# A change to a kernel

A Trainium2 kernel in raw Bass. Each change is traced through the code before it is run; then its result is given, and at the end why.

## The inputs

From the reference program:

~~~python
kernel_name = 'mk_flamingo_gated_d2_seqx_r8_4375a6'
~~~

The reference program's inputs, by name, type and shape:

~~~text
x: float32 [16, 56, 128]
ctx_1024: float32 [16, 1500, 128]
mask_BxS2_bf0: bool [16, 1500]
g_xattn: float32 [2]
g_ffn: float32 [2]
L0_xattn_Wq: float32 [128, 1024]
L0_xattn_Wkv: float32 [128, 2048]
L0_xattn_Wout: float32 [1024, 128]
L0_xattn_bout: float32 [128]
L0_ffn_gate_w: float32 [8, 128]
L0_ffn_gate_b: float32 [8]
L0_ffn_w1: float32 [8, 128, 128]
L0_ffn_b1: float32 [8, 128]
L0_ffn_w2: float32 [8, 128, 128]
L0_ffn_b2: float32 [8, 128]
L0_ffn_w3: float32 [8, 128, 128]
L0_ffn_b3: float32 [8, 128]
L1_xattn_Wq: float32 [128, 128]
L1_xattn_bq: float32 [128]
L1_xattn_Wkv: float32 [128, 256]
L1_xattn_bkv: float32 [256]
L1_xattn_Wout: float32 [128, 128]
L1_xattn_bout: float32 [128]
L1_ffn_P_w: float32 [64, 128]
L1_ffn_U1: float32 [12, 64]
L1_ffn_U2: float32 [12, 64]
L1_ffn_U3: float32 [12, 64]
L1_ffn_W1: float32 [12, 128, 128]
L1_ffn_W2: float32 [12, 128, 128]
L1_ffn_b2: float32 [12, 128]
~~~

## The kernel

This version passes the check below. Parts that the changes do not touch are left out, as marked.

~~~python
from contextlib import ExitStack
import concourse.bass as bass
from concourse import mybir
F32 = mybir.dt.float32
F32R = mybir.dt.float32r
BF16 = mybir.dt.bfloat16
U8 = mybir.dt.uint8
ALU = mybir.AluOpType
ACT = mybir.ActivationFunctionType
AX = mybir.AxisListType.X
P = 128
B, SQ, SK, D = 16, 56, 1500, 128
TOK = B * SQ
NT = TOK // P
HALVES = ((0, 4), (4, 3))
H = 16
DH0 = 64
DH1 = D // H
EPS = 1e-5
BIG = 1e30
KPQ = -(-SK // SQ)
LASTQ = SK - (KPQ - 1) * SQ
QG = 8
NG = SQ // QG
GK = QG * KPQ
CK = GK // 2
UNITS = ((0, 2), (2, 2), (4, 2), (6, 1))
NU = len(UNITS)
SLOTS = 2
AHEAD = 4
KT = 12
SKP = KT * P
HG = 4
GH = H // HG
GROWS = GH * DH1
MASK_ROW = 3 * GROWS
MAX_ROW = MASK_ROW + 1
QCOLS = GH * SQ
PAIRS = H // 2
PQ = 2 * SQ
KC = 3
VH = DH1 + 1
VW = 160
PGROUPS = ((0, 3, 0, 0), (3, 3, 32, 0), (6, 3, 64, 0), (9, 3, 96, 0), (12, 2, 0, 3 * SQ), (14, 2, 32, 3 * SQ))
PBLOCKS = 5
PROWS = (P, P, P, 64, 64)
SCALE1 = float(DH1) ** -0.5
E0, E1 = 8, 12
TOPK1 = 3
PADDR = 64
MIX_TILES = ((0, 1), (2, 3), (4, 5, 6))
MIX = [(t, e4) for tiles in MIX_TILES for e4 in range(E1 // 4) for t in tiles]
def raw(ap):
    return ap.bitcast(F32)
def build(nc, a, out):
    ctx = ExitStack()
    with ctx:
        def sem(name):
            return ctx.enter_context(nc.semaphore(name))
        def sb(name, shape, dt=F32, scope=ctx):
            return scope.enter_context(nc.sbuf_tensor(name, shape, dt))
        bank = [ctx.enter_context(nc.psum_tensor(f"bank{i}", [P, 512], F32)) for i in range(4)]
        wide = [ctx.enter_context(nc.psum_tensor(f"wide{i}", [P, 2, 512], F32)) for i in range(2)]
        PS = [bank[0][:, :], bank[1][:, :], bank[2][:, :], bank[3][:, :],
              wide[0][:, 0, :], wide[0][:, 1, :], wide[1][:, 0, :], wide[1][:, 1, :]]
        x = sb("x", [P, NT, D])
        xn = sb("xn", [P, NT, D])
# ... lines 68 to 96 left out
        G = sb("G", [P, H, D], scope=one)
        M = sb("M", [P, H, D], scope=one)
# ... lines 99 to 141 left out
        V = [sb(f"V{s}", [P, KT, VW], scope=two) for s in range(SLOTS)]
# ... lines 143 to 147 left out
        two.close()
        four = ExitStack()
        f1 = sb("f1", [P, E1, D], scope=four)
        f2 = sb("f2", [P, E1, D], scope=four)
        pwT = sb("pwT", [P, PADDR], scope=four)
        uT = sb("uT", [PADDR, 3 * E1], scope=four)
        fb2 = sb("fb2", [E1, D], scope=four)
        xaT = sb("xaT", [PADDR, TOK], scope=four)
        z = sb("z", [P, NT * 3, E1], scope=four)
        zl = sb("zl", [P, NT * 3, E1], scope=four)
        ez = sb("ez", [P, NT * 3, E1], scope=four)
        sel = sb("sel", [P, NT * 3, E1], scope=four)
        pk = sb("pk", [P, NT * 3, E1], scope=four)
        C = sb("C", [P, NT * 3, E1], scope=four)
        top1 = sb("top1", [P, NT * 3], scope=four)
        top2 = sb("top2", [P, NT * 3], scope=four)
        c3T = sb("c3T", [E1, TOK], scope=four)
        y1 = sb("y1", [P, NT, D], scope=four)
        hg = sb("hg", [P, NT, D], scope=four)
        hT = sb("hT", [P, TOK], scope=four)
        y2 = sb("y2", [P, NT, D], scope=four)
        four.close()
        x_loaded = sem("x_loaded")
        qk_loaded, vo_loaded = sem("qk_loaded"), sem("vo_loaded")
        small_loaded = sem("small_loaded")
        ffn0_loaded = sem("ffn0_loaded")
        ffn1_loaded = sem("ffn1_loaded")
        ctxT_loaded = [sem(f"ctxT_loaded{s}") for s in range(SLOTS)]
        ctxn_loaded = [sem(f"ctxn_loaded{s}") for s in range(SLOTS)]
        v_step = sem("v_step")
        pool_done = sem("pool_done")
        const_done = sem("const_done")
        var_done = sem("var_done")
# ... lines 181 to 204 left out
        k_done, k1_kept, k2_kept = sem("k_done"), sem("k1_kept"), sem("k2_kept")
        v_done, v_kept = sem("v_done"), sem("v_kept")
        kst_loaded = [[sem(f"kst_loaded{s}_{c}") for c in range(KC)] for s in range(SLOTS)]
        qs_done, qm_done = sem("qs_done"), sem("qm_done")
        kones_done, vones_done = sem("kones_done"), sem("vones_done")
        m1_done, m1_kept = sem("m1_done"), sem("m1_kept")
        negm_done, negmT_done = sem("negm_done"), sem("negmT_done")
        c_loaded = [sem(f"c_loaded{s}") for s in range(SLOTS)]
        st_done, exp1_done = sem("st_done"), sem("exp1_done")
        pv_done, pv_bank_free = sem("pv_done"), sem("pv_bank_free")
        sums_done, rden_done, heads_done, oT_done = sem("sums_done"), sem("rden_done"), sem("heads_done"), sem("oT_done")
        xa_done, xa_kept = sem("xa_done"), sem("xa_kept")
        z_done, zsub_done, ez_done = sem("z_done"), sem("zsub_done"), sem("ez_done")
        C_done, c3T_done, c3T_kept = sem("C_done"), sem("c3T_done"), sem("c3T_kept")
        fb_done, fb_kept = sem("fb_done"), sem("fb_kept")
        mix_done, mix_added = sem("mix_done"), sem("mix_added")
        hg_done, hT_done, hT_kept = sem("hg_done"), sem("hT_done"), sem("hT_kept")
        out_done = sem("out_done")
        NUNITS = B * NU
        NTILES = B * KT
        NM = PAIRS * KC
        KDMA = 4
        MIXB = (PS[4], PS[5], PS[6], PS[7], PS[2], PS[3])
        def last_add(m):
            which, n = divmod(m, len(MIX))
            t, e4 = MIX[n]
            tiles = next(tiles for tiles in MIX_TILES if t in tiles)
            before = sum(len(other) for other in MIX_TILES if other[0] < tiles[0])
            return (which * NT + before) * E1 + (4 * e4 + 3) * len(tiles) + tiles.index(t) + 1
        mask_rows = nc.dram_tensor("mask_rows", (B, SKP), F32).ap()
        k12_rows = nc.dram_tensor("k12_rows", (B, P, 2, SKP), F32).ap()
        MB, MB3 = (PS[1], PS[2]), (PS[1], PS[2], PS[0])
        block = ctx.enter_context(nc.Block())
        @block.sync
        def _(sp):
            for name, t in (("wq0", wq0), ("wk0", wk0)):
                sp.dma_start(t[:, :, :], a[name]).then_inc(qk_loaded, 16)
            sp.dma_start(x[:, :, :], a["x"]).then_inc(x_loaded, 16)
            for name, t in (("wv0", wv0), ("wo0", wo0)):
                sp.dma_start(t[:, :, :], a[name]).then_inc(vo_loaded, 16)
            sp.dma_start(ident[:, :], a["ident"]).then_inc(x_loaded, 16)
            sp.dma_start(mask8[:, :], a["mask"]).then_inc(mask_loaded, 16)
            for s in range(SLOTS):
                sp.dma_start(ctxT[s][:, :], a["ctxT"][s]).then_inc(ctxT_loaded[s], 16)
# ... lines 249 to 268 left out
            def stack_keys(b, s, c):
                cols = slice(c * 512, (c + 1) * 512)
                sp.dma_start(raw(kstack[s][MASK_ROW:MASK_ROW + 1, :, cols]),
                             mask_rows[bass.ds(b, 1), cols].unsqueeze(1).to_broadcast([1, HG, 512])).then_inc(kst_loaded[s][c], 16)
                sp.wait_ge(k12_stored[c], (b + 1) * 16)
                for part, src in enumerate((0, 0, 1)):
                    sp.dma_start(raw(kstack[s][part * GROWS:(part + 1) * GROWS, :, cols]),
                                 k12_rows[bass.ds(b, 1), :, src, cols].rearrange("o (g r) n -> r (o g) n", r=GROWS)).then_inc(kst_loaded[s][c], 16)
            def load_max(b, s):
                sp.wait_ge(negmT_done, b + 1)
                dst = qs[s][MAX_ROW:MAX_ROW + 1, :, :, :].rearrange("o g (k h) q -> o (g k) (h q)", k=2)
                for r in range(4):
                    n = min(32, PQ - 32 * r)
                    sp.dma_start(raw(dst[:, :, 32 * r:32 * r + n]), negmT[32 * r:32 * r + PAIRS, 0:n]).then_inc(c_loaded[s], 16)
            sp.wait_ge(mask_stored, 16)
            for s in range(SLOTS):
# ... lines 285 to 290 left out
            def sample(i, s, last):
                b = i * SLOTS + s
                if not (last or (s == 1 and type(b) is int)):
                    sp.wait_ge(v_done, (b + 2) * KC)
                    sp.dma_start(ctxT[1 - s][:, :], a["ctxT"][bass.ds(b + 3, 1)].rearrange("o p n -> (o p) n")).then_inc(ctxT_loaded[1 - s], 16)
                for c in range(KC):
                    if c == 1 and not (last and s == 1):
                        load_max(b + 1, 1 - s)
                    if not last:
                        sp.wait_ge(st_done, b * KT + 4 * (c + 1))
                        stack_keys(b + SLOTS, s, c)
# ... lines 302 to 311 left out
            for n, tiles in enumerate(MIX_TILES):
                sp.wait_ge(x_new, 3 * 2 + n + 1)
                sp.dma_start(out[:, tiles[0]:tiles[-1] + 1, :], x[:, tiles[0]:tiles[-1] + 1, :]).then_inc(out_done, 16)
            sp.wait_ge(out_done, 16 * len(MIX_TILES))
        def keep_v(copy, engine, b, s, c, psum):
            engine.wait_ge(v_done, b * KC + c + 1)
            copy(V[s][:, 4 * c:4 * c + 4, 0:H * VH].rearrange("p t (h e) -> p t h e", e=VH)[:, :, :, 0:DH1],
                 psum.rearrange("p (t h e) -> p t h e", t=4, e=DH1)).then_inc(v_kept, 1)
        @block.gpsimd
        def _(pool):
            for s in range(SLOTS):
                for m, buf in enumerate((qs[s], qm[s])):
                    nc.gpsimd.memset(buf[MASK_ROW:P, :, :, :].bitcast(F32), 0.0).then_inc(pool_done, 1)
                    pool.wait_ge(pool_done, 4 * s + 2 * m + 1)
                    nc.gpsimd.memset(buf[MASK_ROW:MASK_ROW + 1, :, :, :].bitcast(F32), 1.0).then_inc(pool_done, 1)
            for s in range(SLOTS):
                pool.wait_ge(pool_done, 4 * SLOTS + s)
                nc.gpsimd.memset(p0T[s][:, :, :, :], 0.0).then_inc(pool_done, 1)
            pool.wait_ge(pool_done, 5 * SLOTS)
            nc.gpsimd.iota(order_0[:, :, :], [[0, NT], [-1, E0]], base=E0, channel_multiplier=0,
                           allow_small_or_imprecise_dtypes=True).then_inc(order_done, 1)
            nc.gpsimd.iota(order_1[:, :, :], [[0, NT * 3], [-1, E1]], base=E1, channel_multiplier=0,
                           allow_small_or_imprecise_dtypes=True).then_inc(order_done, 1)
            for e in range(2):
                pool.wait_ge(qk_kept[e], H // 2)
            for s in range(SLOTS):
                nc.gpsimd.tensor_copy(qslot[s][:, :], qk[:, s * SQ * H:(s + 1) * SQ * H]).then_inc(qslot_done, 1)
            for e in range(2):
                pool.wait_ge(qk_kept[e], H)
            with pool.Fori(0, B // SLOTS - 1) as i:
                for s in range(SLOTS):
                    b = i * SLOTS + s
                    pool.wait_ge(s0_done, (b + 1) * NU)
                    nc.gpsimd.tensor_copy(qslot[s][:, :], qk[:, bass.ds((b + SLOTS) * (SQ * H), SQ * H)]).then_inc(qslot_done, 1)
            def store_keys(b, c):
                cols = slice(c * 512, (c + 1) * 512)
                pool.wait_ge(k2_kept, b * KC + c + 1)
                pool.dma_start(k12_rows[bass.ds(b, 1), :, :, cols].rearrange("o p k n -> (o p) k n"),
                               raw(k12[:, :, cols])).then_inc(k12_stored[c], 16)
            pool.wait_ge(x_new, 2)
            for s in range(SLOTS):
                nc.gpsimd.memset(kstack[s][MASK_ROW:P, :, :].bitcast(F32), 1.0).then_inc(kones_done, 1)
                pool.wait_ge(kones_done, s + 1)
                nc.gpsimd.memset(V[s][:, :, 0:H * VH].rearrange("p t (h e) -> p t h e", e=VH)[:, :, :, DH1:VH], 1.0).then_inc(vones_done, 1)
                pool.wait_ge(vones_done, 2 * s + 1)
                nc.gpsimd.memset(V[s][:, :, H * VH:VW], 1.0).then_inc(vones_done, 1)
                pool.wait_ge(vones_done, 2 * s + 2)
            for b in range(SLOTS):
                for c in range(KC):
                    store_keys(b, c)
            def expand(dst, b, signal):
                src = q96[:, :, bass.ds(b * SQ, SQ)].bitcast(F32)
                nc.gpsimd.tensor_tensor(dst[0:MASK_ROW, :, :, :], src.unsqueeze(2).to_broadcast([MASK_ROW, HG, GH, SQ]),
                                        own_head[:, :].unsqueeze(1).unsqueeze(3).to_broadcast([MASK_ROW, HG, GH, SQ]),
                                        ALU.mult).then_inc(signal, 1)
            pool.wait_ge(small_loaded, 192)
            pool.wait_ge(q1_kept, HG)
            pool.wait_ge(q2_kept, HG)
            expand(qm[0], 0, qm_done)
            expand(qs[0], 0, qs_done)
            expand(qm[1], 1, qm_done)
            pool.wait_ge(q1_kept, 2 * HG)
            pool.wait_ge(q2_kept, 2 * HG)
            with pool.Fori(0, B // SLOTS - 1) as i:
                for s in range(SLOTS):
                    b = i * SLOTS + s
                    store_keys(b + SLOTS, 0)
                    expand(qs[1 - s], b + 1, qs_done)
                    expand(qm[s], b + SLOTS, qm_done)
                    for c in range(1, KC):
                        store_keys(b + SLOTS, c)
            pool.wait_ge(st_done, (B - SLOTS) * KT)
            expand(qs[1], B - 1, qs_done)
        @block.tensor
        def _(pe):
            def transpose_x(n):
                for j, (t0, nt) in enumerate(HALVES):
                    pe.wait_ge(xn_done, 2 * n + j + 1)
                    for t in range(nt):
                        mm = pe.transpose(PS[4 + j][:, t * P:(t + 1) * P], xn[:, t0 + t, :], ident[:, :])
                    mm.then_inc(xnT_done, 1)
            def add_row(psum, row, n, stop=True):
                return pe.matmul(psum, ones_row[:, :], row, start=False, stop=stop)
            pe.wait_ge(qk_loaded, 32)
            for j in range(4):
                for h in range(4):
                    mm = pe.matmul(PS[j][:, h * D:(h + 1) * D], wq0[:, 4 * j + h, :], wk0[:, 4 * j + h, :], start=True, stop=True)
                mm.then_inc(g_done, 1)
            pe.wait_ge(vo_loaded, 32)
# ... lines 401 to 410 left out
            for n in range(2 * H):
                half, h = divmod(n, H)
                if n >= 4:
                    pe.wait_ge(qk_kept[n % 2], n // 2 - 1)
                pe.matmul(PS[n % 4][:, 0:448], G[:, h, :], xT[:, half * 448:(half + 1) * 448], start=True, stop=True).then_inc(qk_done, 1)
            def scores0(par, u, s):
                first, cnt = UNITS[u]
                for g in range(cnt):
                    grp = first + g
                    i0 = grp * QG
                    kind = 0 if i0 + QG <= LASTQ else (1 if i0 < LASTQ else 2)
                    dst = PS[par][:, g * 256:g * 256 + GK]
                    keys = ctxT[s][:, 0:KPQ * SQ].rearrange("p (t i) -> p i t", i=SQ)[:, i0:i0 + QG, :]
                    pe.matmul(dst, qslot[s][:, i0 * H:(i0 + QG) * H], keys, start=True, stop=False)
                    mm = pe.matmul(dst, pick[:, :], blockm[:, kind, :], start=False, stop=True)
                mm.then_inc(s0_done, 1)
            def transposes0(u, par):
                first, cnt = UNITS[u]
                for g in range(cnt):
                    mm = pe.transpose(PS[2 + par][0:CK, g * P:(g + 1) * P], own[par][:, g, :], ident[:, :])
                mm.then_inc(p0T_done, 1)
            def values0(u, par, s):
                first, cnt = UNITS[u]
                for g in range(cnt):
                    for c in range(2):
                        mm = pe.matmul(PS[4 + 2 * par][:, g * P:(g + 1) * P], ctxn[s][:, 2 * (first + g) + c, :],
                                       p0T[par][:, g, c, :], start=(c == 0), stop=(c == 1))
                mm.then_inc(ac_done, 1)
            def next_sample(s, nxt):
                pe.wait_ge(ctxT_loaded[s], 16 * (nxt + 1))
                pe.wait_ge(qslot_done, nxt * SLOTS + s + 1)
# ... lines 442 to 491 left out
            def width(s):
                return HALVES[s % 2][0] * P, HALVES[s % 2][1] * P
            def layer1(s):
                t0, w = width(s)
                if s >= 2:
                    pe.wait_ge(l1_kept, s - 1)
                pe.matmul(PS[s % 2][:, 0:w], w1[:, s // 2, :], xT[:, t0:t0 + w], start=True, stop=True).then_inc(l1_done, 1)
            def layer2(s):
                t0, w = width(s)
                pe.wait_ge(l1_kept, s + 1)
                if s >= 2:
                    pe.wait_ge(l2_kept, s - 1)
                pe.matmul(PS[2 + s % 2][:, 0:w], w2[:, s // 2, :], h1[s % 2][:, 0:w], start=True, stop=True).then_inc(l2_done, 1)
            def layer3(s):
                t0, w = width(s)
                pe.wait_ge(l2_kept, s + 1)
                if s >= 2:
                    pe.wait_ge(l3_kept, s - 1)
                for t in range(w // P):
                    mm = pe.matmul(PS[4 + s % 2][:, t * P:(t + 1) * P], h2[s % 2][:, t * P:(t + 1) * P], w3[:, s // 2, :], start=True, stop=True)
                mm.then_inc(l3_done, 1)
            def keys(b, s, c, psum):
                if c == 0:
                    if not (type(b) is int and b == 0):
                        pe.wait_ge(v_kept, b * KC)
                else:
                    pe.wait_ge(k2_kept, b * KC + c)
                pe.matmul(psum, wk1[:, :], ctxT[s][:, c * 512:(c + 1) * 512], start=True, stop=True).then_inc(k_done, 1)
            def values(b, s, c, psum):
                if c == 0:
                    pe.wait_ge(k2_kept, (b + 1) * KC)
                else:
                    pe.wait_ge(v_kept, b * KC + c)
                for t in range(4):
                    mm = pe.matmul(psum[:, t * P:(t + 1) * P], ctxT[s][:, (4 * c + t) * P:(4 * c + t + 1) * P], wv1[:, :], start=True, stop=True)
                mm.then_inc(v_done, 1)
            NS = 2 * E0
# ... lines 529 to 563 left out
            PVB = PS[3]
            def maximum(b, s, n, m, first=None):
# ... lines 566 to 578 left out
                pe.matmul(psum[0:PQ, :], q, kstack[s][0:MAX_ROW, pair // 2, c * 512:(c + 1) * 512],
                          start=True, stop=True).then_inc(m1_done, 1)
            def pick_rows(which, j, psum):
                t0, nt = HALVES[j]
                for c in range(PBLOCKS):
                    mm = pe.matmul(psum[:, 0:nt * P], pick_out[0:PROWS[c], which, c, :], pv[0:PROWS[c], c, t0 * P:(t0 + nt) * P],
                                   start=(c == 0), stop=(c == PBLOCKS - 1))
                return mm
            def scores1(s, t):
                for g in range(HG):
                    mm = pe.matmul(wide[t % 2][:, g // 2, (g % 2) * QCOLS:(g % 2 + 1) * QCOLS],
                                   kstack[s][:, g, t * P:(t + 1) * P], qs[s][:, g, :, :], start=True, stop=True)
                mm.then_inc(st_done, 1)
            def values1(s, t):
                p = p1[t % 3][:, :, :].rearrange("p a c -> p (a c)")
                for g, (head, cnt, row, col) in enumerate(PGROUPS):
                    mm = pe.matmul(PVB[row:row + 32, col:col + cnt * SQ], V[s][:, t, VH * head:VH * head + 32],
                                   p[:, head * SQ:(head + cnt) * SQ],
                                   start=(t == 0 and g < 4), stop=(t == KT - 1), skip_group_check=True)
                mm.then_inc(pv_done, 1)
# ... lines 599 to 607 left out
            def body1(i, last):
                for s in range(SLOTS):
                    b = i * SLOTS + s
                    final = last and s == 1
                    for t in range(KT):
# ... lines 613 to 627 left out
                        if not last:
# ... lines 629 to 632 left out
                            if t in (7, 9, 10):
                                values(b + SLOTS, s, (7, 9, 10).index(t), PS[0])
                        if t + 2 == KT and not final:
                            pe.wait_ge(c_loaded[1 - s], 64 * (i + s + 1))
                            pe.wait_ge(qs_done, b + 2)
# ... lines 638 to 650 left out
            pick_rows(0, 1, PS[1]).then_inc(heads_done, 1)
            for j, (t0, nt) in enumerate(HALVES):
                pe.wait_ge(oT_done, j + 1)
                for t in range(nt):
                    dst = PS[2 + j][:, t * P:(t + 1) * P]
                    pe.matmul(dst, oT[:, (t0 + t) * P:(t0 + t + 1) * P], wo1[:, :], start=True, stop=False)
                    mm = add_row(dst, rows[:, D:2 * D], D)
                mm.then_inc(o_done, 1)
            transpose_x(3)
            pe.wait_ge(xT_done, 8)
            pe.wait_ge(ffn1_loaded, 80)
            pe.wait_ge(x_new, 6)
            for j in range(2):
                pe.matmul(PS[2 + j][0:PADDR, 0:448], pwT[:, :], xT[:, j * 448:(j + 1) * 448], start=True, stop=True).then_inc(xa_done, 1)
            pe.wait_ge(xa_kept, 2)
            for t in range(NT):
                mm = pe.matmul(PS[2][:, t * 3 * E1:(t + 1) * 3 * E1], xaT[:, t * P:(t + 1) * P], uT[:, :], start=True, stop=True)
            mm.then_inc(z_done, 1)
            def mixture(which, group, src, w):
                for n, (t, e4) in enumerate(MIX):
                    if t not in MIX_TILES[group]:
                        continue
                    m = which * len(MIX) + n
                    if m >= len(MIXB):
                        pe.wait_ge(mix_added, last_add(m - len(MIXB)))
                    elif m == 4:
                        pe.wait_ge(zsub_done, 1)
                    pe.matmul(MIXB[m % len(MIXB)], src[:, t * P:(t + 1) * P],
                              w[:, 4 * e4:4 * e4 + 4, :].rearrange("p e d -> p (e d)"), start=True, stop=True).then_inc(mix_done, 1)
            def turn_hidden(group):
                tiles = MIX_TILES[group]
                pe.wait_ge(hg_done, group + 1)
                if group >= 2:
                    pe.wait_ge(hT_kept, group - 1)
                for i, t in enumerate(tiles):
                    mm = pe.transpose(PS[group % 2][:, i * P:(i + 1) * P], hg[:, t, :], ident[:, :])
                mm.then_inc(hT_done, 1)
            mixture(0, 0, xT, f1)
            pe.wait_ge(C_done, 1)
            for j, (t0, nt) in enumerate(HALVES):
                for t in range(nt):
                    mm = pe.transpose(PS[j][0:E1, t * P:(t + 1) * P], C[:, 3 * (t0 + t) + 2, :], ident[:, :])
                mm.then_inc(c3T_done, 1)
            pe.wait_ge(c3T_kept, 2)
            for j, (t0, nt) in enumerate(HALVES):
                for t in range(nt):
                    mm = pe.matmul(PS[j][:, t * P:(t + 1) * P], c3T[:, (t0 + t) * P:(t0 + t + 1) * P], fb2[:, :], start=True, stop=True)
                mm.then_inc(fb_done, 1)
            mixture(0, 1, xT, f1)
            mixture(0, 2, xT, f1)
            pe.wait_ge(fb_kept, 2)
            turn_hidden(0)
            turn_hidden(1)
            pe.wait_ge(hT_kept, 1)
            mixture(1, 0, hT, f2)
            turn_hidden(2)
            pe.wait_ge(hT_kept, 3)
            mixture(1, 1, hT, f2)
            mixture(1, 2, hT, f2)
        @block.scalar
        def _(act):
            def norm_parts(n):
                for j, (t0, nt) in enumerate(HALVES):
                    act.wait_ge(var_done, 2 * n + j + 1)
                    nc.scalar.activation(sd[:, t0:t0 + nt], mv[:, t0:t0 + nt, 1], ACT.Sqrt, bias=eps[:, 0:1]).then_inc(sd_done, 1)
                act.wait_ge(xnT_done, 2 * n + 1)
                nc.scalar.copy(xT[:, 0:512], PS[4]).then_inc(xT_done, 1)
            for j in range(4):
                act.wait_ge(g_done, j + 1)
                nc.scalar.mul(G[:, 4 * j:4 * j + 4, :].rearrange("p h d -> p (h d)"), PS[j], DH0 ** -0.5).then_inc(g_kept, 1)
            norm_parts(0)
            act.wait_ge(small_loaded, 192)
            nc.scalar.activation(tg[:, 0:2], gates[:, 0:2], ACT.Tanh).then_inc(ac_bank_free, 1)
            nc.scalar.activation(tg[:, 2:4], gates[:, 2:4], ACT.Tanh).then_inc(ac_bank_free, 1)
            qk_t = qk[:, :].rearrange("p (t h) -> p h t", h=H)
            act.wait_ge(mask_stored, 16)
            for n in range(0, 2 * H, 2):
                half, h = divmod(n, H)
                act.wait_ge(qk_done, n + 1)
                nc.scalar.copy(qk_t[:, h, half * 448:(half + 1) * 448], PS[n % 4][:, 0:448]).then_inc(qk_kept[0], 1)
            def exp0(u, par, n):
                first, cnt = UNITS[u]
                act.wait_ge(max0_done, n + 1)
                for g in range(cnt):
                    ins = nc.scalar.activation(p0[par][:, g, :], PS[par][:, g * 256:g * 256 + GK], ACT.Exp,
                                               bias=nmax0[:, par, g:g + 1], accum_out=psum0[:, par, g:g + 1])
                ins.then_inc(exp0_done, 1)
            def body0(i, last):
                for k in range(SLOTS * NU):
                    n = i * (SLOTS * NU) + k
                    if not (last and k + AHEAD >= SLOTS * NU):
                        act.wait_ge(norm0_done, n + 3)
                        exp0((k + AHEAD) % NU, (k + AHEAD) % 2, n + AHEAD)
                    act.wait_ge(ac_done, n + 1)
                    first, cnt = UNITS[k % NU]
                    start = (i * SLOTS + k // NU) * (SQ * H) + first * P
                    nc.scalar.copy(qk[:, bass.ds(start, cnt * P)], PS[4 + 2 * (k % 2)][:, 0:cnt * P]).then_inc(ac_bank_free, 1)
            exp0(0, 0, 0)
            exp0(1, 1, 1)
            act.wait_ge(norm0_done, 1)
            exp0(2, 0, 2)
            act.wait_ge(norm0_done, 2)
            exp0(3, 1, 3)
            with act.Fori(0, B // SLOTS - 1) as i:
                body0(i, False)
            body0(B // SLOTS - 1, True)
            norm_parts(1)
            act.wait_ge(gate_sub, 1)
            nc.scalar.activation(left[:, :, :], probs[:, :, :], ACT.Exp).then_inc(gate_exp, 1)
            def relu1(s):
                w = HALVES[s % 2][1] * P
                act.wait_ge(l1_done, s + 1)
                if s >= 2:
                    act.wait_ge(l2_done, s - 1)
                nc.scalar.activation(h1[s % 2][:, 0:w], PS[s % 2][:, 0:w], ACT.Relu, bias=b12[:, 0, s // 2:s // 2 + 1]).then_inc(l1_kept, 1)
            def relu2(s):
                w = HALVES[s % 2][1] * P
                act.wait_ge(l2_done, s + 1)
                if s >= 2:
                    act.wait_ge(l3_done, s - 1)
                nc.scalar.activation(h2[s % 2][:, 0:w], PS[2 + s % 2][:, 0:w], ACT.Relu, bias=b12[:, 1, s // 2:s // 2 + 1]).then_inc(l2_kept, 1)
            def keep_k1(b, c, psum):
                act.wait_ge(k_done, b * KC + c + 1)
                if not (type(b) is int and b == 0):
                    act.wait_ge(k12_stored[c], b * 16)
                nc.scalar.activation(k12[:, 0, c * 512:(c + 1) * 512], psum, ACT.Identity, bias=bcol[:, 0:1]).then_inc(k1_kept, 1)
            NS = 2 * E0
# ... lines 778 to 788 left out
            for m in range(2 * HG):
                j, g = divmod(m, HG)
                act.wait_ge(q_done, m + 1)
                nc.scalar.activation(q96[:, g, j * 448:(j + 1) * 448], PS[m % 4][0:MASK_ROW, 0:448], ACT.Identity, bias=bq1[:, g:g + 1]).then_inc(q1_kept, 1)
            def body1(i, last):
                for s in range(SLOTS):
                    b = i * SLOTS + s
                    for t in range(KT):
                        act.wait_ge(st_done, b * KT + t + 1)
                        nc.scalar.activation(p1[t % 3][:, :, :], wide[t % 2][:, :, 0:2 * QCOLS], ACT.Exp, scale=SCALE1).then_inc(exp1_done, 1)
                        if not last and t in (3, 5, 7):
                            keep_k1(b + SLOTS, (t - 3) // 2, PS[0])
                        if not last and t in (9, 11):
                            keep_v(nc.scalar.copy, act, b + SLOTS, s, (t - 9) // 2, PS[0])
            with act.Fori(0, B // SLOTS - 1) as i:
                body1(i, False)
            body1(B // SLOTS - 1, True)
            norm_parts(3)
            for j in range(2):
                act.wait_ge(xa_done, j + 1)
                nc.scalar.copy(xaT[:, j * 448:(j + 1) * 448], PS[2 + j][0:PADDR, 0:448]).then_inc(xa_kept, 1)
            act.wait_ge(zsub_done, 1)
            nc.scalar.activation(ez[:, :, :], zl[:, :, :], ACT.Exp).then_inc(ez_done, 1)
            for j, (t0, nt) in enumerate(HALVES):
                act.wait_ge(c3T_done, j + 1)
                nc.scalar.copy(c3T[:, t0 * P:(t0 + nt) * P], PS[j][0:E1, 0:nt * P]).then_inc(c3T_kept, 1)
            for j, (t0, nt) in enumerate(HALVES):
                act.wait_ge(fb_done, j + 1)
                nc.scalar.copy(y2[:, t0:t0 + nt, :].rearrange("p t d -> p (t d)"), PS[j][:, 0:nt * P]).then_inc(fb_kept, 1)
            for group, tiles in enumerate(MIX_TILES):
                act.wait_ge(mix_added, last_add(MIX.index((tiles[-1], E1 // 4 - 1))))
                part = slice(tiles[0], tiles[-1] + 1)
                nc.scalar.activation(hg[:, part, :], y1[:, part, :], ACT.Gelu).then_inc(hg_done, 1)
                act.wait_ge(hT_done, group + 1)
                nc.scalar.copy(hT[:, tiles[0] * P:(tiles[-1] + 1) * P], PS[group % 2][:, 0:len(tiles) * P]).then_inc(hT_kept, 1)
        @block.vector
        def _(dve):
            steps = [0]
            def link(ins):
                steps[0] += 1
                ins.then_inc(v_step, 1)
                dve.wait_ge(v_step, steps[0])
            def layernorm(n, update=None):
                for j, (t0, nt) in enumerate(HALVES):
                    tiles = range(t0, t0 + nt)
                    if update is not None:
                        update(j).then_inc(x_new, 1)
                        dve.wait_ge(x_new, 2 * n + j - 1)
                    for t in tiles:
                        ins = nc.vector.bn_stats(stats[:, t, :], x[:, t, :])
                    link(ins)
                    for t in tiles:
                        ins = nc.vector.bn_aggr(mv[:, t, :], stats[:, t, :])
                    ins.then_inc(var_done, 1)
                    dve.wait_ge(sd_done, 2 * n + j + 1)
                    link(nc.vector.reciprocal(rstd[:, t0:t0 + nt], sd[:, t0:t0 + nt]))
                    for t in tiles:
                        ins = nc.vector.tensor_scalar(xn[:, t, :], x[:, t, :], mv[:, t, 0:1], rstd[:, t:t + 1], ALU.subtract, ALU.mult)
                    ins.then_inc(xn_done, 1)
            def keep_xT(n):
                dve.wait_ge(xnT_done, 2 * n + 2)
                nc.vector.tensor_copy(xT[:, 512:TOK], PS[5][:, 0:TOK - 512]).then_inc(xT_done, 1)
            def add_gated(src, j, gate):
                t0, nt = HALVES[j]
                part = x[:, t0:t0 + nt, :].rearrange("p t d -> p (t d)")
                return nc.vector.scalar_tensor_tensor(out=part, in0=src, scalar=tg[:, gate:gate + 1], in1=part,
                                                      op0=ALU.mult, op1=ALU.add)
            def bc(ap, n):
                return ap.unsqueeze(2).to_broadcast([P, ap.shape[1], n])
            link(nc.vector.memset(eps[:, :], EPS))
            nc.vector.memset(ones_row[:, :], 1.0)
# ... lines 860 to 877 left out
            def max0(u, par, n):
                cnt = UNITS[u][1]
                dve.wait_ge(s0_done, n + 1)
                nc.vector.tensor_reduce(nmax0[:, par, 0:cnt], PS[par].rearrange("p (g k) -> p g k", g=2)[:, 0:cnt, 0:GK],
                                        AX, ALU.max, negate=True).then_inc(max0_done, 1)
            def norm0(u, par, n):
                cnt = UNITS[u][1]
                dve.wait_ge(exp0_done, n + 1)
                nc.vector.reciprocal(rsum0[:, par, 0:cnt], psum0[:, par, 0:cnt]).then_inc(recip0_done, 1)
                dve.wait_ge(recip0_done, n + 1)
                for c in range(2):
                    half = slice(64 * c, 64 * c + 64)
                    ins = nc.vector.tensor_tensor(own[par][half, 0:cnt, :], p0[par][half, 0:cnt, c * CK:(c + 1) * CK],
                                                  rsum0[half, par, 0:cnt].unsqueeze(2).to_broadcast([64, cnt, CK]), ALU.mult)
                ins.then_inc(norm0_done, 1)
            def keep_p0T(u, par, n):
                cnt = UNITS[u][1]
                dve.wait_ge(p0T_done, n + 1)
                for c in range(2):
                    half = slice(64 * c, 64 * c + 64)
                    ins = nc.vector.tensor_copy(p0T[par][:, 0:cnt, c, half],
                                                PS[2 + par][0:CK, 0:cnt * P].rearrange("p (g q) -> p g q", g=cnt)[:, :, half])
                ins.then_inc(p0T_kept, 1)
            def body0(i, last):
                for k in range(SLOTS * NU):
                    n = i * (SLOTS * NU) + k
                    keep_p0T(k % NU, k % 2, n)
                    if not (last and k + AHEAD >= SLOTS * NU):
                        max0((k + AHEAD) % NU, (k + AHEAD) % 2, n + AHEAD)
                    if not (last and k + 3 >= SLOTS * NU):
                        dve.wait_ge(p0T_done, n + 2)
                        norm0((k + 3) % NU, (k + 3) % 2, n + 3)
# ... lines 910 to 922 left out
            def add_attention0(j):
                dve.wait_ge(o_done, j + 1)
                return add_gated(PS[j][:, 0:HALVES[j][1] * P], j, 0)
# ... lines 926 to 936 left out
            def first_largest(vals, pick_, top, n, order):
                link(nc.vector.tensor_reduce(top, vals, AX, ALU.max))
                link(nc.vector.tensor_tensor(pick_, vals, bc(top, n), ALU.is_equal))
                link(nc.vector.tensor_tensor(pick_, pick_, order, ALU.mult))
                link(nc.vector.tensor_reduce(top, pick_, AX, ALU.max))
                link(nc.vector.tensor_tensor(pick_, pick_, bc(top, n), ALU.is_equal))
# ... lines 943 to 948 left out
            link(nc.vector.tensor_tensor(pick0[:, :, :], pick0[:, :, :], probs[:, :, 1:2].to_broadcast([P, NT, E0]), ALU.mult))
            nc.vector.tensor_tensor(cw[:, :, :], cw[:, :, :], pick0[:, :, :], ALU.add).then_inc(cw_done, 1)
            for j, (t0, nt) in enumerate(HALVES):
                dve.wait_ge(cwT_done, j + 1)
# ... lines 953 to 957 left out
            def keep_k2(b, c, psum):
                dve.wait_ge(k1_kept, b * KC + c + 1)
                cols = slice(c * 512, (c + 1) * 512)
                nc.vector.scalar_tensor_tensor(out=k12[:, 1, cols], in0=psum, scalar=bcol[:, 0:1], in1=k12[:, 0, cols].bitcast(F32),
                                               op0=ALU.add, op1=ALU.subtract).then_inc(k2_kept, 1)
            for s in range(2 * E0):
                t0, nt = HALVES[s % 2]
# ... lines 965 to 980 left out
            def add_experts0(j):
                t0, nt = HALVES[j]
                dve.wait_ge(l3_kept, 2 * E0 - 1 + j)
                return add_gated(acc0[:, t0:t0 + nt, :].rearrange("p t d -> p (t d)"), j, 1)
# ... lines 985 to 988 left out
            for m in range(2 * HG):
# ... lines 990 to 992 left out
                nc.vector.scalar_tensor_tensor(out=part, in0=PS[m % 4][GROWS:2 * GROWS, 0:448], scalar=bq1[GROWS:2 * GROWS, g:g + 1],
                                               in1=part.bitcast(F32), op0=ALU.add, op1=ALU.subtract).then_inc(q2_kept, 1)
            def keep_max(b, m, first=None):
                c, pair = divmod(m, PAIRS)
                dve.wait_ge(m1_done, b * NM + m + 1)
                psum = MB[m % 2] if first is None else MB3[first % 3]
                nc.vector.tensor_reduce(mx3[:, pair, c:c + 1], psum[0:PQ, :], AX, ALU.max).then_inc(m1_kept, 1)
            def turn_max(b):
                dve.wait_ge(m1_kept, (b + 1) * NM)
                nc.vector.tensor_reduce(negm[0:PQ, 0:PAIRS].bitcast(F32R), mx3[:, :, :], AX, ALU.max, negate=True).then_inc(negm_done, 1)
                dve.wait_ge(negm_done, b + 1)
                nc.vector.transpose(negmT[:, :], negm[:, :]).then_inc(negmT_done, 1)
            def keep_pv(b):
                dve.wait_ge(pv_done, (b + 1) * KT)
                toks = bass.ds(b * SQ, SQ)
                nc.vector.tensor_copy(pv[:, 0:3, toks], PS[3][:, 0:3 * SQ].rearrange("p (c q) -> p c q", c=3))
                nc.vector.tensor_copy(pv[0:64, 3:5, toks], PS[3][0:64, 3 * SQ:5 * SQ].rearrange("p (c q) -> p c q", c=2)).then_inc(pv_bank_free, 1)
            def invert_sums(j, psum):
                t0, nt = HALVES[j]
                dve.wait_ge(sums_done, j + 1)
                nc.vector.reciprocal(rden[:, t0 * P:(t0 + nt) * P], psum[:, 0:nt * P]).then_inc(rden_done, 1)
            def divide(j, psum):
                t0, nt = HALVES[j]
                toks = slice(t0 * P, (t0 + nt) * P)
                dve.wait_ge(heads_done, j + 1)
                dve.wait_ge(rden_done, j + 1)
                link(nc.vector.tensor_tensor(oT[:, toks], psum[:, 0:nt * P], rden[:, toks], ALU.mult))
                nc.vector.tensor_scalar(oT[:, toks], oT[:, toks], bcol[:, 1:2], None, ALU.add).then_inc(oT_done, 1)
            for m in range(NM):
                keep_max(0, m, first=m)
# ... lines 1023 to 1025 left out
            def body1(i, last):
                for s in range(SLOTS):
                    b = i * SLOTS + s
                    final = last and s == 1
                    for t in range(KT):
                        for m in (2 * t, 2 * t + 1):
# ... lines 1032 to 1035 left out
                            if m % 2 == 0:
                                if not last and t in (2, 4, 6):
                                    keep_k2(b + SLOTS, (t - 2) // 2, PS[0])
                                if t == KT - 1:
                                    keep_pv(b)
                        if t == KT - 5 and not final:
                            turn_max(b + 1)
                        if final and t == 3:
                            invert_sums(0, PS[0])
                        if final and t == 6:
                            divide(0, PS[0])
                    if not last:
                        keep_v(nc.vector.tensor_copy, dve, b + SLOTS, s, 2, PS[0])
            with dve.Fori(0, B // SLOTS - 1) as i:
# ... lines 1050 to 1053 left out
            def add_attention1(j):
                dve.wait_ge(o_done, 2 + j + 1)
                return add_gated(PS[2 + j][:, 0:HALVES[j][1] * P], j, 2)
            layernorm(3, add_attention1)
            keep_xT(3)
            dve.wait_ge(z_done, 1)
            link(nc.vector.tensor_copy(z[:, :, :].rearrange("p a e -> p (a e)"), PS[2][:, 0:NT * 3 * E1]))
            link(nc.vector.tensor_reduce(top2[:, :], z[:, :, :], AX, ALU.max))
            nc.vector.tensor_tensor(zl[:, :, :], z[:, :, :], bc(top2[:, :], E1), ALU.subtract).then_inc(zsub_done, 1)
            for k in range(TOPK1):
                first_largest(z[:, :, :], pk[:, :, :], top1[:, :], E1, order_1[:, :, :])
                if k == 0:
                    link(nc.vector.tensor_copy(sel[:, :, :], pk[:, :, :]))
                else:
                    link(nc.vector.tensor_tensor(sel[:, :, :], sel[:, :, :], pk[:, :, :], ALU.add))
                if k < TOPK1 - 1:
                    link(nc.vector.scalar_tensor_tensor(out=z[:, :, :], in0=pk[:, :, :], scalar=-BIG, in1=z[:, :, :], op0=ALU.mult, op1=ALU.add))
            dve.wait_ge(ez_done, 1)
            link(nc.vector.tensor_tensor(C[:, :, :], ez[:, :, :], sel[:, :, :], ALU.mult))
            link(nc.vector.tensor_reduce(top1[:, :], C[:, :, :], AX, ALU.add))
            link(nc.vector.reciprocal(top1[:, :], top1[:, :]))
            nc.vector.tensor_tensor(C[:, :, :], C[:, :, :], bc(top1[:, :], E1), ALU.mult).then_inc(C_done, 1)
            dve.wait_ge(C_done, 1)
            def add_experts(which, group, dst):
                tiles = MIX_TILES[group]
                count = (which * NT + tiles[0]) * E1
                for e in range(E1):
                    for i, t in enumerate(tiles):
                        m = which * len(MIX) + MIX.index((t, e // 4))
                        if e % 4 == 0:
                            dve.wait_ge(mix_done, m + 1)
                        coef = C[:, 3 * t + which, e:e + 1]
                        src = MIXB[m % len(MIXB)][:, (e % 4) * D:(e % 4 + 1) * D]
                        if which == 0 and e == 0:
                            ins = nc.vector.tensor_scalar(dst[:, t, :], src, coef, None, ALU.mult)
                        else:
                            if e > 0:
                                dve.wait_ge(mix_added, count - len(tiles) + 1)
                            ins = nc.vector.scalar_tensor_tensor(out=dst[:, t, :], in0=src, scalar=coef, in1=dst[:, t, :],
                                                                 op0=ALU.mult, op1=ALU.add)
                        ins.then_inc(mix_added, 1)
                        count += 1
                return count
            for group in range(len(MIX_TILES)):
                add_experts(0, group, y1)
            dve.wait_ge(fb_kept, 2)
            for group, tiles in enumerate(MIX_TILES):
                dve.wait_ge(mix_added, add_experts(1, group, y2))
                part = slice(tiles[0], tiles[-1] + 1)
                nc.vector.scalar_tensor_tensor(out=x[:, part, :], in0=y2[:, part, :], scalar=tg[:, 3:4], in1=x[:, part, :],
                                               op0=ALU.mult, op1=ALU.add).then_inc(x_new, 1)
def kernel(**inputs):
    import numpy as np
    import concourse.bacc as bacc
    from concourse.bass_utils import run_bass_kernel_spmd
    v = {k: np.asarray(t) for k, t in inputs.items()}
    ctx = v["ctx_1024"]
    ctxT = np.zeros((B, P, SKP), ctx.dtype)
    ctxT[:, :, :SK] = ctx.transpose(0, 2, 1)
    ctxn = np.zeros((B, KPQ * SQ, D), ctx.dtype)
    ctxn[:, :SK] = ctx
    ctxn = ctxn.reshape(B, KPQ, 2 * NG, 4, D).transpose(0, 3, 1, 2, 4).reshape(B, CK, 2 * NG, D)
    pick = np.zeros((QG, QG, H), np.float32)
    block = np.full((QG, 3, QG, KPQ), -BIG, np.float32)
    for i in range(QG):
        pick[i, i] = 1
        for kind, whole in enumerate((QG, LASTQ % QG, 0)):
            block[i, kind, i, :KPQ - (i >= whole)] = 0
    pick_out = np.zeros((P, 2, PBLOCKS, P), np.float32)
# ... lines 1123 to 1128 left out
    def heads(w, transposed):
        w = w.T if transposed else w
        return w.reshape(H, DH0, D).transpose(1, 0, 2)
    wkv0, wkv1 = v["L0_xattn_Wkv"], v["L1_xattn_Wkv"]
    inner = H * DH0
    arrays = {
# ... lines 1135 to 1146 left out
        "wq1": np.tile(v["L1_xattn_Wq"].reshape(D, HG, 1, GROWS), (1, 1, 3, 1)).reshape(D, HG, MASK_ROW),
        "bq1": np.tile(v["L1_xattn_bq"].reshape(HG, GROWS).T, (3, 1)),
        "own_head": np.tile(np.repeat(np.eye(GH, dtype=np.float32), DH1, axis=0), (3, 1)),
# ... lines 1150 to 1169 left out
    aps = {k: nc.dram_tensor(f"in_{k}", t.shape, mybir.dt.from_np(t.dtype), kind="ExternalInput").ap()
           for k, t in arrays.items()}
    out = nc.dram_tensor("out", (TOK, D), F32, kind="ExternalOutput").ap()
# ... lines 1173 to 1176 left out
~~~

## The check

Each version is built for the chip and then run in the instruction-level simulator with its race detector on. The run must end, and the outputs must be finite and agree with the reference within bounds. A version can fail by a data race, a semaphore race, a deadlock, NaN or inf, wrong values, a read of memory that it has not written, or a refusal by the build. The simulator fills memory that was never written with NaN and refuses most reads of bytes that still belong to an earlier tile.

## Change 1, to the kernel above

~~~diff
--- before.py
+++ after.py
@@ -49,6 +49,7 @@
 TOPK1 = 3
 PADDR = 64
 MIX_TILES = ((0, 1), (2, 3), (4, 5, 6))
+ON_DVE = [e for e in range(E1) if e % 4 < 3]
 MIX = [(t, e4) for tiles in MIX_TILES for e4 in range(E1 // 4) for t in tiles]
 def raw(ap):
     return ap.bitcast(F32)
@@ -162,6 +163,7 @@
         top1 = sb("top1", [P, NT * 3], scope=four)
         top2 = sb("top2", [P, NT * 3], scope=four)
         c3T = sb("c3T", [E1, TOK], scope=four)
+        rest = sb("rest", [P, NT, E1 // 4, D], scope=four)
         y1 = sb("y1", [P, NT, D], scope=four)
         hg = sb("hg", [P, NT, D], scope=four)
         hT = sb("hT", [P, TOK], scope=four)
@@ -217,7 +219,8 @@
         z_done, zsub_done, ez_done = sem("z_done"), sem("zsub_done"), sem("ez_done")
         C_done, c3T_done, c3T_kept = sem("C_done"), sem("c3T_done"), sem("c3T_kept")
         fb_done, fb_kept = sem("fb_done"), sem("fb_kept")
-        mix_done, mix_added = sem("mix_done"), sem("mix_added")
+        mix_done, mix_added, mix_scaled = sem("mix_done"), sem("mix_added"), sem("mix_scaled")
+        rest_pair, rest_done, y_done = sem("rest_pair"), sem("rest_done"), sem("y_done")
         hg_done, hT_done, hT_kept = sem("hg_done"), sem("hT_done"), sem("hT_kept")
         out_done = sem("out_done")
         NUNITS = B * NU
@@ -230,7 +233,7 @@
             t, e4 = MIX[n]
             tiles = next(tiles for tiles in MIX_TILES if t in tiles)
             before = sum(len(other) for other in MIX_TILES if other[0] < tiles[0])
-            return (which * NT + before) * E1 + (4 * e4 + 3) * len(tiles) + tiles.index(t) + 1
+            return (which * NT + before) * len(ON_DVE) + (3 * e4 + 2) * len(tiles) + tiles.index(t) + 1
         mask_rows = nc.dram_tensor("mask_rows", (B, SKP), F32).ap()
         k12_rows = nc.dram_tensor("k12_rows", (B, P, 2, SKP), F32).ap()
         MB, MB3 = (PS[1], PS[2]), (PS[1], PS[2], PS[0])
@@ -382,6 +385,13 @@
                         store_keys(b + SLOTS, c)
             pool.wait_ge(st_done, (B - SLOTS) * KT)
             expand(qs[1], B - 1, qs_done)
+            for n in range(2 * len(MIX_TILES)):
+                tiles = MIX_TILES[n % 3]
+                part = slice(tiles[0], tiles[-1] + 1)
+                pool.wait_ge(mix_scaled, (n // 3) * len(MIX) + MIX.index((tiles[-1], E1 // 4 - 1)) + 1)
+                nc.gpsimd.tensor_tensor(rest[:, part, 0, :], rest[:, part, 0, :], rest[:, part, 1, :], ALU.add).then_inc(rest_pair, 1)
+                pool.wait_ge(rest_pair, n + 1)
+                nc.gpsimd.tensor_tensor(rest[:, part, 0, :], rest[:, part, 0, :], rest[:, part, 2, :], ALU.add).then_inc(rest_done, 1)
         @block.tensor
         def _(pe):
             def transpose_x(n):
@@ -673,6 +683,7 @@
                     m = which * len(MIX) + n
                     if m >= len(MIXB):
                         pe.wait_ge(mix_added, last_add(m - len(MIXB)))
+                        pe.wait_ge(mix_scaled, m - len(MIXB) + 1)
                     elif m == 4:
                         pe.wait_ge(zsub_done, 1)
                     pe.matmul(MIXB[m % len(MIXB)], src[:, t * P:(t + 1) * P],
@@ -699,14 +710,10 @@
             mixture(0, 1, xT, f1)
             mixture(0, 2, xT, f1)
             pe.wait_ge(fb_kept, 2)
-            turn_hidden(0)
-            turn_hidden(1)
-            pe.wait_ge(hT_kept, 1)
-            mixture(1, 0, hT, f2)
-            turn_hidden(2)
-            pe.wait_ge(hT_kept, 3)
-            mixture(1, 1, hT, f2)
-            mixture(1, 2, hT, f2)
+            for group in range(len(MIX_TILES)):
+                turn_hidden(group)
+                pe.wait_ge(hT_kept, group + 1)
+                mixture(1, group, hT, f2)
         @block.scalar
         def _(act):
             def norm_parts(n):
@@ -809,18 +816,41 @@
                 nc.scalar.copy(xaT[:, j * 448:(j + 1) * 448], PS[2 + j][0:PADDR, 0:448]).then_inc(xa_kept, 1)
             act.wait_ge(zsub_done, 1)
             nc.scalar.activation(ez[:, :, :], zl[:, :, :], ACT.Exp).then_inc(ez_done, 1)
+            def weigh(which, group):
+                for n, (t, e4) in enumerate(MIX):
+                    if t not in MIX_TILES[group]:
+                        continue
+                    m = which * len(MIX) + n
+                    act.wait_ge(mix_done, m + 1)
+                    nc.scalar.activation(rest[:, t, e4, :], MIXB[m % len(MIXB)][:, 3 * D:4 * D], ACT.Copy,
+                                         scale=C[:, 3 * t + which, 4 * e4 + 3:4 * e4 + 4]).then_inc(mix_scaled, 1)
+            def gelu(group):
+                act.wait_ge(y_done, group + 1)
+                part = slice(MIX_TILES[group][0], MIX_TILES[group][-1] + 1)
+                nc.scalar.activation(hg[:, part, :], y1[:, part, :], ACT.Gelu).then_inc(hg_done, 1)
+            def keep_hT(group):
+                tiles = MIX_TILES[group]
+                act.wait_ge(hT_done, group + 1)
+                nc.scalar.copy(hT[:, tiles[0] * P:(tiles[-1] + 1) * P], PS[group % 2][:, 0:len(tiles) * P]).then_inc(hT_kept, 1)
+            act.wait_ge(C_done, 1)
+            weigh(0, 0)
             for j, (t0, nt) in enumerate(HALVES):
                 act.wait_ge(c3T_done, j + 1)
                 nc.scalar.copy(c3T[:, t0 * P:(t0 + nt) * P], PS[j][0:E1, 0:nt * P]).then_inc(c3T_kept, 1)
             for j, (t0, nt) in enumerate(HALVES):
                 act.wait_ge(fb_done, j + 1)
                 nc.scalar.copy(y2[:, t0:t0 + nt, :].rearrange("p t d -> p (t d)"), PS[j][:, 0:nt * P]).then_inc(fb_kept, 1)
-            for group, tiles in enumerate(MIX_TILES):
-                act.wait_ge(mix_added, last_add(MIX.index((tiles[-1], E1 // 4 - 1))))
-                part = slice(tiles[0], tiles[-1] + 1)
-                nc.scalar.activation(hg[:, part, :], y1[:, part, :], ACT.Gelu).then_inc(hg_done, 1)
-                act.wait_ge(hT_done, group + 1)
-                nc.scalar.copy(hT[:, tiles[0] * P:(tiles[-1] + 1) * P], PS[group % 2][:, 0:len(tiles) * P]).then_inc(hT_kept, 1)
+            weigh(0, 1)
+            gelu(0)
+            weigh(0, 2)
+            keep_hT(0)
+            gelu(1)
+            weigh(1, 0)
+            keep_hT(1)
+            gelu(2)
+            weigh(1, 1)
+            keep_hT(2)
+            weigh(1, 2)
         @block.vector
         def _(dve):
             steps = [0]
@@ -1076,9 +1106,9 @@
             dve.wait_ge(C_done, 1)
             def add_experts(which, group, dst):
                 tiles = MIX_TILES[group]
-                count = (which * NT + tiles[0]) * E1
-                for e in range(E1):
-                    for i, t in enumerate(tiles):
+                count = (which * NT + tiles[0]) * len(ON_DVE)
+                for e in ON_DVE:
+                    for t in tiles:
                         m = which * len(MIX) + MIX.index((t, e // 4))
                         if e % 4 == 0:
                             dve.wait_ge(mix_done, m + 1)
@@ -1093,15 +1123,32 @@
                                                                  op0=ALU.mult, op1=ALU.add)
                         ins.then_inc(mix_added, 1)
                         count += 1
-                return count
-            for group in range(len(MIX_TILES)):
-                add_experts(0, group, y1)
-            dve.wait_ge(fb_kept, 2)
-            for group, tiles in enumerate(MIX_TILES):
-                dve.wait_ge(mix_added, add_experts(1, group, y2))
+            def add_rest(which, group, dst):
+                tiles = MIX_TILES[group]
                 part = slice(tiles[0], tiles[-1] + 1)
+                dve.wait_ge(rest_done, which * len(MIX_TILES) + group + 1)
+                dve.wait_ge(mix_added, last_add(which * len(MIX) + MIX.index((tiles[-1], E1 // 4 - 1))))
+                nc.vector.tensor_tensor(dst[:, part, :], dst[:, part, :], rest[:, part, 0, :], ALU.add).then_inc(y_done, 1)
+            def update(group):
+                tiles = MIX_TILES[group]
+                part = slice(tiles[0], tiles[-1] + 1)
+                add_rest(1, group, y2)
+                dve.wait_ge(y_done, len(MIX_TILES) + group + 1)
                 nc.vector.scalar_tensor_tensor(out=x[:, part, :], in0=y2[:, part, :], scalar=tg[:, 3:4], in1=x[:, part, :],
                                                op0=ALU.mult, op1=ALU.add).then_inc(x_new, 1)
+            add_experts(0, 0, y1)
+            add_experts(0, 1, y1)
+            add_rest(0, 0, y1)
+            add_experts(0, 2, y1)
+            add_rest(0, 1, y1)
+            dve.wait_ge(fb_kept, 2)
+            add_experts(1, 0, y2)
+            add_rest(0, 2, y1)
+            add_experts(1, 1, y2)
+            update(0)
+            add_experts(1, 2, y2)
+            update(1)
+            update(2)
 def kernel(**inputs):
     import numpy as np
     import concourse.bacc as bacc
~~~

### Trace

1. The diff, hunk by hunk.
 - `ON_DVE` is new: the experts with `e % 4 < 3`, that is 0, 1, 2, 4, 5, 6, 8, 9, 10.
 - `rest` is a new SBUF buffer [128, 7, 3, 128] fp32, placed between `c3T` and `y1` in scope four.
 - New semaphores: `mix_scaled`, `rest_pair`, `rest_done`, `y_done`.
 - `last_add` counts 9 adds per tile instead of 12.
 - GpSimd gains six pairs of adds over `rest`.
 - PE: `mixture` gains a `mix_scaled` wait, and the tail becomes turn, wait, mixture per group.
 - ScalarE: `weigh` reads columns 384:512 of the `MIXB` banks; the gelu and `hT` copies are reordered.
 - VectorE: `add_experts` covers nine experts; `add_rest` and `update` are new, and the call order is interleaved.

2. Space and aliasing. `rest` takes 7·3·128·4 = 10752 bytes per partition and shifts `y1`, `hg`, `hT`, `y2`. Scope four opens after `two.close()`, so it reuses those bytes. Two `V` buffers take 15360 bytes, and two `kstack` buffers of at least 4·1536·4 = 24576 bytes each take 49152 more. Scope four comes to about 52 KB. Some scope declarations are left out, so the exact total cannot be formed. Could a shifted buffer be written while attention still reads the old bytes? `weigh` starts after `C_done`, which follows `z_done`, which PE raises after all its attention matmuls. The `y1` writes also follow `C_done`. Pool's adds follow `mix_scaled`. Ordered.

3. `last_add` by hand. For m=0 (t=0, e4=0): 0 + 2·2 + 0 + 1 = 5. DVE's adds in group 0 run e=0 (counts 1, 2), e=1 (3, 4), e=2 (5, 6), so tile 0's last read of its first bank is count 5. For m=12 (t=4): 4·9 + 2·3 + 1 = 43, against 36 + 7. For m=41: (7+4)·9 + 8·3 + 2 + 1 = 126 = 14·9. The `add_experts` calls keep the order (0,0), (0,1), (0,2), (1,0), (1,1), (1,2), and `add_rest` raises `y_done` instead, so the counts hold.

4. The accumulation wait `mix_added >= count - len(tiles) + 1`. In group 0 at e=1, t=0, count=2 asks for 1, the add of e=0 on tile 0. At e=4 (fourth in the list), count=6 asks for 5, the e=2 add. The `e % 4 == 0` test still meets 0, 4 and 8, so each bank's `mix_done` wait remains. For `which=1`, e=0 reads `y2` after `fb_kept >= 2`.

5. `weigh` and bank reuse. `MIX` has 21 entries: groups 0:6, 6:12, 12:21. ScalarE's calls follow group order, so `mix_scaled` reaches m+1 after matmul m. PE overwrites bank m%6 only after both `last_add(m-6)` and `mix_scaled >= m-5`. At m=6 these are 5 and 1, both for m=0; at m=41 they are for m=35. Neither reader can be overtaken by PE.

6. Operands of `weigh`. `C` is [128, 21, 12]; the slice `4*e4+3:4*e4+4` of row `3*t+which` is [128, 1], a per-partition scale, complete at `C_done`, which ScalarE awaits. The Trainium skill's ScalarE page gives scale as an immediate or a [128,1] pointer. The source is PSUM and the output SBUF fp32, legal for ScalarE. GpSimd only touches SBUF here.

7. Do ScalarE and VectorE meet in one bank? After `mix_done >= m+1`, DVE reads columns 0:384 and ScalarE columns 384:512 of the same bank, with no wait between them. These are two reads at disjoint addresses, so no value depends on their order, and there is no read-write race. The Trainium skill's PSUM page, however, says that on silicon a ScalarE read with a VectorE read on one bank and quadrant raises `PSUM_COLLISION`, even at disjoint columns, with wrong data for the readers. This is a real hardware hazard. Whether the check's bank rule counts two reads as a conflict is not shown by the code. It remains open, and is the only one so far.

8. Pool. The waits are 6, 12, 21, 27, 33, 42, the last `weigh` of each group. The second add waits `rest_pair >= n+1` on the first, so its in-place `rest[:, part, 0, :]` is ordered across the Q7 cores. Every slot e4 = 0..2 is written before being read.

9. Reuse of `rest` by the second layer. Could `weigh(1, 0)` overwrite rows 0:2 while DVE still reads them? On ScalarE `gelu(0)` precedes it and waits `y_done >= 1`, raised by `add_rest(0, 0)`, which itself awaited `rest_done >= 1`. Likewise `gelu(1)` (2) precedes `weigh(1, 1)`, and `gelu(2)` (3) precedes `weigh(1, 2)`. Closed for all three groups.

10. `y_done` order on DVE is (0,0)=1, (0,1)=2, (0,2)=3, then updates 4, 5, 6; `update` waits `3+group+1`. `add_rest` awaits `last_add` of the group's final tile: 18 for group 0 and 81 for layer 2's group 0. Before adding, every partial sum is complete. `x_new` still rises in group order for the output DMA.

11. Removed waits. ScalarE's direct `mix_added` wait before Gelu is replaced by `y_done`, which follows it. PE's former `hT_kept` 1 and 3 become 1, 2, 3. `turn_hidden(2)` rewrites PS[0] after `hT_kept >= 1`, and `turn_hidden(0)` after `fb_kept >= 2`.

12. Deadlock walk. PE issues m=0..5 (with `zsub_done` at m=4) before awaiting `C_done`, so `weigh(0, 0)` finishes, then the c3T and fb copies follow. m=6..11 need DVE group 0 and `mix_scaled` 1..6. DVE finishes group 1, then `add_rest(0, 0)`; `gelu(0)` goes on. m=18 needs `mix_scaled` 13, from `weigh(0, 2)`, which comes after `gelu(0)`, already released. `keep_hT(0)` comes after `weigh(0, 2)`, whose matmuls PE issued before `turn_hidden(0)`. m=21..26 need only values up to `last_add(20)` and `mix_scaled` 21, both earlier. `gelu(1)` needs `y_done` 2, before DVE's `add_experts(1, 0)`. `keep_hT(1)` follows `weigh(1, 0)`, served by that mixture; `gelu(2)` needs `add_rest(0, 2)`, after DVE's layer-2 group 0, whose matmuls are out. m=27..32 need `mix_scaled` 27, already reached. The last group runs the same way and all queues drain.

13. Weighing. Counts, reuse, values and progress all close: three quarters of the experts go through DVE, the fourth of each bank through ScalarE and Pool, and their sum is the old sum. The riskiest access is the shared-bank read of step 7. As memory accesses it is two reads, and the PE write on either side is ordered by `mix_done` and by the pair of waits in `mixture`. The forecast is a pass, with a bank conflict between the two readers as the main alternative.

Verdict before the run: it passes the check (chance of passing: 64 in 100).

### Result

The version failed with a data race.

~~~text
PsumBankConflict: PSUM bank conflict (core 0): DVE READ(wide0) and the earlier Activation READ(wide0) both use PSUM bank 4, partitions 0-31, and nothing orders them: the earlier instruction is Activation instruction #523 and engine DVE is only synchronized with Activation instructions through #522.
Prior Instruction I-3164 : ACT Activation wait:S[mix_done]>=1 out=[dt.float32@rest_set:[[2688, 128], [1, 128]]] in=[dt.float32@wide0_set+384:[[1024, 128], [1, 128]], 0, dt.float32@C_set+3:[[252, 128], [1, 1]], 0] func=ActivationFunctionType.Copy  update:S[mix_scaled]++1
Current Instruction I-4318 : DVE TensorScalarPtr wait:S[mix_done]>=1 out=[dt.float32@y1_set:[[896, 128], [1, 128]]] in=[dt.float32@wide0_set:[[1024, 128], [1, 128]], dt.float32@C_set:[[252, 128], [1, 1]]] op0=AluOpType.mult reverse0=False op1=AluOpType.bypass reverse1=False apply_transpose=False is_tensor_scalar_addr=False is_scalar_tensor_tensor=False is_tensor_tensor_scan=False negate_second_output=False  update:S[mix_added]++1
~~~

## Trying a fix

Step 7 already found this fault and left the check's rule open. The message settles it: bank 4 is `wide0`, PS[4], for m=0. The Activation read starts at column 384 and the DVE read at 0; both wait only for `mix_done` 1. A repair must order the two readers.

~~~diff
--- before.py
+++ after.py
@@ -1113,4 +1113,5 @@
                         if e % 4 == 0:
                             dve.wait_ge(mix_done, m + 1)
+                            dve.wait_ge(mix_scaled, m + 1)
                         coef = C[:, 3 * t + which, e:e + 1]
                         src = MIXB[m % len(MIXB)][:, (e % 4) * D:(e % 4 + 1) * D]
~~~

ScalarE now reads each bank first, and PE's wait on `last_add(m - 6)` orders the next round. All 42 matmuls are covered. The new risk is a cycle: `gelu(0)` follows `weigh(0, 1)`, `gelu(1)` follows `weigh(0, 2)`, and `gelu(2)` follows `weigh(1, 0)`, so the scales that DVE needs before each `y_done` come earlier on ScalarE. No count or buffer changes. A fault hidden in the untested tail remains possible, but a pass is likely. Chance of passing: 88 in 100.

The patched version passed the check.

The pass confirms the cause and the absence of a deadlock in the check; nothing was run on a chip. The patch cures the fault: each first VectorE read follows ScalarE's read of that bank, and later ones follow in queue order. It gives up their overlap within a bank and keeps the split of work. "A repair must order the two readers" is too strong: one reader per bank would also do.

## Why change 1 failed

The deciding rule is the PSUM page's: no two engines may use one bank and quadrant at once, reads against reads included. The check applies it by bank and partitions. Before the change, only VectorE read the `MIXB` results in this phase.

A chip would be harmed when the reads overlap: the page measures `PSUM_COLLISION` and wrong data for the readers. This kernel on a chip: not run.

The trace in hindsight. Step 7 found the pair of reads and stated the collision rule and its wrong data. Just before that, it argued that "no value depends on their order", which the page it cited contradicts: colliding readers mostly get wrong data. It left the question open because the code does not show whether the check counts reads. Step 13 then leaned on "As memory accesses it is two reads", the idea that the page rejects. The PE waits of step 5 order PE against each reader and say nothing about the readers between themselves. Step 12 gives the queue order that decides whether a wait of VectorE on `mix_scaled` can close a cycle; the patched version added that wait and ran to the end.

To carry over. When a change splits one PSUM bank's columns between ScalarE and VectorE, look for a semaphore that orders the two reads: by the PSUM page two engines' reads of one bank and quadrant collide when they overlap in time, even at disjoint columns, and a shared wait on the producer does not order them.
